# A change to a kernel

A Trainium2 kernel in Tile. Each change is traced through the code before it is run; then its result is given, and at the end why.

## The inputs

The reference program's inputs, by name, type and shape:

~~~text
x: float32 [12500, 256]
src: int32 [200000]
dst: int32 [200000]
L0_gnn_W_pre: float32 [256, 256]
L0_gnn_b_pre: float32 [256]
L0_gnn_W1: float32 [256, 256]
L0_gnn_b1: float32 [256]
L0_gnn_W2: float32 [256, 256]
L0_gnn_b2: float32 [256]
L0_gnn_W_post: float32 [256, 256]
L0_gnn_b_post: float32 [256]
L1_gnn_weight: float32 [256, 256]
L1_gnn_attn_l: float32 [4, 64]
L1_gnn_attn_r: float32 [4, 64]
~~~

## The kernel

This version passes the check below. Parts that the changes do not touch are left out, as marked.

~~~python
from contextlib import ExitStack
import concourse.bass as bass
import concourse.tile as tile
from concourse import mybir
from concourse._compat import with_exitstack
from concourse.masks import make_identity
F32 = mybir.dt.float32
BF16 = mybir.dt.bfloat16
I32 = mybir.dt.int32
AF = mybir.ActivationFunctionType
ALU = mybir.AluOpType
AX = mybir.AxisListType
PSUM = bass.MemoryType.PSUM
DRAM = bass.MemoryType.DRAM
P = 128
# ... lines 16 to 36 left out
):
    nc = tc.nc
    N, D = x.shape
    (E,) = src.shape
    H, C = attn_l.shape
    KC = D // P
    WT = 2
    WN = WT * P
    NW = -(-N // WN)
    NT = NW * WT
    ET = -(-E // P)
    EG = -(-ET // P)
    U = -(-E // (NW * P)) + 2
    assert EG * P >= ET + U and N <= E and D == H * C
    DA = D + 2 * H
    const = ctx.enter_context(tc.tile_pool(name="const", bufs=1))
    work = ctx.enter_context(tc.tile_pool(name="work", bufs=2))
    psum = ctx.enter_context(tc.tile_pool(name="psum", bufs=2, space=PSUM))
    dram = ctx.enter_context(tc.tile_pool(name="dram", bufs=1, space=DRAM))
# ... lines 56 to 61 left out
    nc.gpsimd.iota(iota_n, pattern=[[1, WN]], base=0, channel_multiplier=0,
                   allow_small_or_imprecise_dtypes=True)
    eps = const.tile([P, 1], F32, name="eps")
    nc.vector.memset(eps, EPS)
    src_t = const.tile([P, EG * P], I32, name="src_t")
# ... lines 67 to 71 left out
    rows = const.tile([P, NT, D], F32, name="rows")
# ... lines 73 to 80 left out
    with tc.tile_pool(name="prep", bufs=1) as prep:
        full = E // (P * P)
        whole, rest = divmod(E - full * P * P, P)
        def load_edges(e, pad, name):
# ... lines 85 to 89 left out
            at = full * P * P
# ... lines 91 to 124 left out
        lo = prep.tile([P, EG, NW], F32, name="lo")
        nc.gpsimd.iota(lo, pattern=[[0, EG], [WN, NW]], base=0, channel_multiplier=0,
                       allow_small_or_imprecise_dtypes=True)
        number = prep.tile([P, EG, NW], F32, name="number")
        nc.gpsimd.iota(number, pattern=[[P, EG], [0, NW]], base=0, channel_multiplier=1,
                       allow_small_or_imprecise_dtypes=True)
# ... lines 131 to 136 left out
        ends = prep.tile([P, EG, NW], F32, name="ends")
        nc.vector.scalar_tensor_tensor(ends, number, 1.0, may, op0=ALU.add, op1=ALU.mult)
# ... lines 139 to 154 left out
    with tc.tile_pool(name="deg", bufs=1) as deg:
# ... lines 156 to 168 left out
        B = 16
        for t0 in range(0, ET, B):
            n = min(B, ET - t0)
            hot_p = deg.tile([P, B, P], BF16, name="hot_p", bufs=2)
            hot_t = deg.tile([P, B, NT], BF16, name="hot_t", bufs=2)
# ... lines 174 to 181 left out
        nc.scalar.activation(root, count, AF.Sqrt, bias=1.0)
# ... lines 183 to 229 left out
    def add_edges(table):
        with tc.tile_pool(name="edges", bufs=2) as ep:
            for w in range(NW):
                why = "made on the chip from tile numbers, which are in these bounds"
                first = nc.values_load(bounds[0:1, 0, w:w + 1], min_val=0, max_val=ET - 1,
                                       skip_runtime_bounds_check_because=why)
                end = nc.values_load(bounds[0:1, 1, w:w + 1], min_val=0, max_val=ET,
                                     skip_runtime_bounds_check_because=why)
                with tc.For_i(first, end, U) as t:
# ... lines 239 to 244 left out
                    for j in range(U):
                        got = ep.tile([P, D], F32, name="got", bufs=16)
                        nc.gpsimd.indirect_dma_start(
                            out=got, out_offset=None, in_=table[:],
                            in_offset=bass.IndirectOffsetOnAxis(ap=frm[:, j:j + 1], axis=0))
                        hot = ep.tile([P, WN], F32, name="hot", bufs=4)
# ... lines 251 to 303 left out
        got = work.tile([P, WT, DA], F32, name="xa")
# ... lines 305 to 309 left out
    G = 7
    left = table3[:].rearrange("n (a h) -> (n a) h", h=H)
    with tc.tile_pool(name="att", bufs=2) as ap:
        for t0 in range(0, NT, G):
            g = min(G, NT - t0)
            xa = ap.tile([P, G, DA], F32, name="xg", bufs=3)
            al = ap.tile([P, G, H], F32, name="al", bufs=3)
            for j in range(g):
                nc.gpsimd.indirect_dma_start(
                    out=xa[:, j, :], out_offset=None, in_=table3[:],
                    in_offset=bass.IndirectOffsetOnAxis(ap=dst_i[:, t0 + j:t0 + j + 1], axis=0))
                nc.gpsimd.indirect_dma_start(
                    out=al[:, j, :], out_offset=None, in_=left,
                    in_offset=bass.IndirectOffsetOnAxis(ap=al_i[:, t0 + j:t0 + j + 1], axis=0))
# ... lines 324 to 336 left out
            res = ap.tile([P, G, D], F32, name="res", bufs=3)
            for j in range(g):
# ... lines 339 to 341 left out
                mix = ap.tile([P, C], F32, name="mix")
# ... lines 343 to 372 left out
):
    nc = tc.nc
    N, D = x.shape
    (E,) = src.shape
    H, C = attn_l.shape
    KC = D // P
    J = 14
    CE = J * P
    NCH = -(-E // CE)
    NT = -(-N // P)
    assert D == H * C
    M = 112
    LAG = 96
    OFF = 2 * LAG + P
# ... lines 387 to 390 left out
    DA = D + 2 * H
    DR = D + H
    G = 7
    NG = NT // G
    assert NG * G == NT
    nj = [min(J, -(-(E - c * CE) // P)) for c in range(NCH)]
    complete = [min(max((M * c - LAG) // P, 0), NT) for c in range(NCH)] + [NT]
    assert NCH <= P and complete[NCH - 1] >= NT - 2
    const = ctx.enter_context(tc.tile_pool(name="fconst", bufs=1))
    dram = ctx.enter_context(tc.tile_pool(name="fdram", bufs=1, space=DRAM))
    table1 = dram.tile([NT * P, D1], F32, name="ftable1")
    table2 = dram.tile([NT * P, D], F32, name="ftable2")
    kept_x = dram.tile([NT * P, D], F32, name="kept_x")
    AC = -(-N // CE)
# ... lines 405 to 413 stand in the diff
    iota_w = const.tile([P, P], F32, name="iota_w")
    nc.gpsimd.iota(iota_w, pattern=[[1, P]], base=0, channel_multiplier=0,
                   allow_small_or_imprecise_dtypes=True)
    eps = const.tile([P, 1], F32, name="feps")
    nc.vector.memset(eps, EPS)
    warm = const.tile([P, 1], F32, name="warm")
    nc.scalar.activation(warm, eps, AF.Sqrt)
    src_t = const.tile([P, NCH, J], I32, name="fsrc_t")
    to_t = const.tile([P, NCH, J], F32, name="to_t")
    offs = const.tile([1, NCH], I32, name="offs")
    dinv = const.tile([P, NT], F32, name="fdinv")
# ... lines 425 to 431 stand in the diff
    from_0 = const.tile([P, TW, J], F32, name="from_0")
    keeps = const.tile([NCH, 2], F32, name="keeps")
    counted = const.tile([1, 1], F32, name="fcounted")
    lane = const.tile([P, 1], F32, name="lane")
    nc.gpsimd.iota(lane, pattern=[[0, 1]], base=0, channel_multiplier=1,
                   allow_small_or_imprecise_dtypes=True)
    wf = const.tile([P, KC, D], F32, name="wf")
    bb = const.tile([2, D], F32, name="bb")
    with tc.tile_pool(name="fprep", bufs=1) as prep:
        LB = 16
        R = 2 * LB
        NL = 2 * LAG + P
        L = 7
        c_of = [0, 28, 56, 84, 105, NCH]
        NPT = len(c_of) - 1
        CP = [c_of[k + 1] - c_of[k] for k in range(NPT)]
        Q = [n // L for n in CP]
        I = J * max(Q)
        BLOCK = 4 * max(CP)
        JB = [min(BLOCK // n, J) for n in CP]
        NA = NT * P // LB
        AW = [(n * M + NL) // LB + 2 for n in CP]
        AW = [n + n % 2 for n in AW]
        assert all(n % L == 0 for n in CP) and M % LB == 0 and max(AW) <= 256
        a_of = [max(M * c - LAG, 0) // LB for c in c_of[:-1]]
        w_of = [0] + [((M * c - LAG) // P) // G * G for c in c_of[1:-1]] + [NT]
        last = E - (NCH - 1) * CE
        edges = ExitStack()
        rows_p = edges.enter_context(tc.tile_pool(name="frows", bufs=1))
        def load_edges(e, pad, name):
            t = rows_p.tile([NCH, CE], I32, name=name)
            if last < CE:
                nc.vector.memset(t[:, last:], pad)
            some = (NCH - 1) // 16 * 16
            for c0, c1 in ((0, some), (some, NCH - 1)):
                nc.sync.dma_start(t[c0:c1, :],
                                  e[c0 * CE:c1 * CE].rearrange("(c e) -> c e", e=CE))
# ... lines 469 to 502 left out
        nc.gpsimd.iota(iota_r, pattern=[[1, R], [0, BLOCK]], base=0, channel_multiplier=0,
                       allow_small_or_imprecise_dtypes=True)
# ... lines 505 to 512 left out
        nc.gpsimd.iota(iota_a, pattern=[[0, L], [1, max(AW)]], base=0, channel_multiplier=0,
                       allow_small_or_imprecise_dtypes=True)
        sel = prep.tile([2 * R, P // LB, P], F32, name="sel")
        nc.gpsimd.memset(sel, 0.0)
        for r0, base, keep in ((0, 0, [-1, LB - 1]), (R, LB, [1, -LB])):
# ... lines 518 to 527 left out
        near = rows_p.tile([NCH, CE], F32, name="near_f")
# ... lines 529 to 570 left out
        with tc.tile_pool(name="wpsum", bufs=2, space=PSUM) as psum:
# ... lines 572 to 589 left out
        with tc.tile_pool(name="fpsum", bufs=2, space=PSUM) as psum, \
                tc.tile_pool(name="cpsum", bufs=1, space=PSUM) as cpsum:
# ... lines 592 to 609 left out
            for k, q in enumerate(Q):
                nc.tensor.matmul(pa[:J * q, k, :], low_q[k].rearrange("c j q -> c (j q)"),
                                 by_kl[:, k, :], start=True, stop=True)
                nc.scalar.activation(a_bf[:J * q, k, :], pa[:J * q, k, :], AF.Copy,
                                     scale=1.0 / LB, bias=-float(a_of[k]))
# ... lines 615 to 627 left out
            def stats(g):
                w0 = g * G
# ... lines 630 to 638 left out
            def count_block(k, j0):
                m = min(JB[k], J - j0)
                n, q_n, rows = CP[k], Q[k], J * Q[k]
                hot = prep.tile([P, R * BLOCK], BF16, name="hot_r", bufs=2)
                hot = hot[:, :R * m * n].rearrange("p (r j c) -> p r j c", j=m, c=n)
                near = near_t[:, None, j0:j0 + m, c_of[k]:c_of[k + 1]]
# ... lines 645 to 648 left out
                    parts[k] = cpsum.tile([I, R, L], F32, name="tiles", bufs=2)[:rows]
# ... lines 650 to 655 left out
            def place(k):
                rows, aw = J * Q[k], AW[k]
                tiles = prep.tile([I, R, L], BF16, name="tiles_b", bufs=2)[:rows]
                nc.scalar.activation(tiles, parts[k], AF.Copy)
                hot = prep.tile([I, L * max(AW)], BF16, name="hot_n", bufs=2)
                hot = hot[:rows, :L * aw].rearrange("i (l a) -> i l a", a=aw)
# ... lines 662 to 670 left out
                w0, w1 = w_of[k], w_of[k + 1]
                nw = w1 - w0
# ... lines 673 to 688 left out
            def norms(k):
                w0, w1 = w_of[k], w_of[k + 1]
# ... lines 691 to 695 left out
            def scale(both):
# ... lines 697 to 704 left out
                for i in range(G):
# ... lines 706 to 711 left out
                    else:
                        nc.scalar.activation(h, h, AF.Relu, bias=nb[:, w:w + 1],
                                             scale=sc[:, w:w + 1])
# ... lines 715 to 718 left out
            n_stats, due, late = 1, [], None
# ... lines 720 to 724 left out
            for s, (k, j0) in enumerate(blocks):
# ... lines 726 to 732 left out
                if late is not None:
                    place(late)
                    late = None
                    due.append((s + 2, k - 1 if k and j0 == 0 else k))
                if j0 + JB[k] >= J:
                    late = k
# ... lines 739 to 748 left out
            place(late)
            due.append((len(blocks), late))
            while n_stats < NG or due:
                if to_scale and to_scale[0] + 1 < n_stats:
                    scale(False)
                one_more()
                if due:
                    norms(due.pop(0)[1])
            while to_scale:
                scale(True)
# ... lines 759 to 761 left out
        psum = wpsum.enter_context(tc.tile_pool(name="kpsum", bufs=1, space=PSUM))
# ... lines 763 to 765 left out
        some = prep.tile([P, 1], F32, name="degs")
        nc.vector.tensor_reduce(some, deg, AX.X, ALU.add)
        nc.tensor.transpose(pk[:, 1, :], some, ident)
        nc.vector.tensor_reduce(counted, pk[:, 1, :], AX.X, ALU.add)
        nc.vector.tensor_scalar(counted, counted, float(E + NT * P), None, op0=ALU.is_equal)
        wide = prep.tile([NCH, P], F32, name="wide")
        nc.vector.tensor_copy(wide, base.to_broadcast([NCH, P]))
# ... lines 773 to 779 stand in the diff
        nc.vector.tensor_copy(root_t, pr)
        nc.sync.dma_start(roots, root_t)
        wpsum.close()
    wb = const.tile([P, KC, D], F32, name="fwb")
    wo = const.tile([P, KC, D], F32, name="fwo")
    b2c = const.tile([P, KC], F32, name="fb2c")
    bob = const.tile([P, D], F32, name="fbob")
    wg = const.tile([P, KC, DA], F32, name="fwg")
    def check_chunks(work, psum):
        last = E - (NCH - 1) * CE
        far = work.tile([P, 2, NCH], F32, name="far2", bufs=1)
        nc.vector.tensor_reduce(far[:, 0, :], to_t, AX.X, ALU.min)
        c, (n, r) = NCH - 1, divmod(last, P)
        nc.vector.tensor_reduce(far[:, 1, :c], to_t[:, :c, :], AX.X, ALU.max)
        nc.vector.tensor_reduce(far[:, 1, c:], to_t[:, c, None, :n], AX.X, ALU.max)
        if r:
            nc.vector.tensor_tensor(far[:r, 1, c:], far[:r, 1, c:], to_t[:r, c, n:n + 1], ALU.max)
        pt = psum.tile([P, KC + 1, P], F32, name="fpt", bufs=1)
        for i in range(2):
            nc.tensor.transpose(pt[:NCH, i, :], far[:, i, :], ident)
        ends = work.tile([NCH, 2], F32, name="far_ends", bufs=1)
        nc.vector.tensor_reduce(ends[:, 0:1], pt[:NCH, 0, :], AX.X, ALU.min)
        nc.vector.tensor_reduce(ends[:, 1:2], pt[:NCH, 1, :], AX.X, ALU.max)
        nc.vector.tensor_scalar(ends[:, 0:1], ends[:, 0:1], 0.0, None, op0=ALU.is_ge)
        nc.vector.tensor_tensor(ends[:, 1:2], ends[:, 1:2], keeps[:, 1:2], ALU.is_lt)
        nc.vector.tensor_mul(ends[:, 0:1], ends[:, 0:1], ends[:, 1:2])
        nc.vector.tensor_mul(ends[:, 0:1], ends[:, 0:1], keeps[:, 0:1])
        nc.tensor.transpose(pt[:1, 2, :NCH], ends[:, 0:1], ident[:NCH, :NCH])
        kept = work.tile([1, 1], F32, name="n_kept", bufs=1)
        nc.vector.tensor_reduce(kept, pt[:1, 2, :NCH], AX.X, ALU.add)
        nc.vector.tensor_add(kept, kept, counted)
        nc.vector.tensor_scalar(bad_row, kept, -1.0, float(NCH + 1), op0=ALU.mult, op1=ALU.add)
    def first_chunk():
        n0 = (NT - TW) * P
        for i in range(TW):
            nc.vector.tensor_scalar(from_0[:, i, :], src_t[:, 0, :], float(n0 + i * P), None,
                                    op0=ALU.subtract)
        nc.vector.tensor_scalar(src_0, src_t[:, 0, :], n0 - 1, None, op0=ALU.min)
# ... lines 818 to 823 stand in the diff
        nc.scalar.dma_start(b2c, b2.rearrange("(k p) -> p k", p=P))
        nc.scalar.dma_start(bob, b_post.partition_broadcast(P))
        for i, a in enumerate((attn_r, attn_l)):
            ar = work.tile([P, D], F32, name="far", bufs=1)
            nc.scalar.dma_start(ar, a.rearrange("h c -> (h c)").partition_broadcast(P))
            for k in range(KC):
                prod = work.tile([P, H, C], F32, name="fprod", bufs=1)
                nc.vector.tensor_mul(prod.rearrange("p h c -> p (h c)"), wg[:, k, :D], ar)
                nc.vector.tensor_reduce(wg[:, k, D + i * H:D + (i + 1) * H], prod, AX.X,
                                        ALU.add)
    def convolve(ep, table, stride, width, ahead, with_sum, psum, prepare, finish, lacking=False):
        state = {"w": 0, "n": 0}
        due, taken = [], {}
        new_rows = [max(min(P, NT * P - P * w - BW), 0) for w in range(NT)]
        def at(t, step, fills=None, then=None):
            d = {"t": t, "n": state["n"], "step": step, "fills": fills, "then": then}
            state["n"] += 1
            due.append(d)
            return d
        def do(d):
            if d in due:
                due.remove(d)
                if d["fills"]:
                    if taken.get(d["fills"]) is not None:
                        do(taken[d["fills"]])
                    taken[d["fills"]] = d["then"]
                d["step"](d["t"])
        def run(now=None):
            while due:
                d = min(due, key=lambda d: (d["t"], d["n"]))
# ... lines 854 to 856 left out
        def new_buf():
            buf = work.tile([P, KC, LW_BUF], F32, name="buf", bufs=2)
            sbuf = work.tile([1, LW_BUF], F32, name="sbuf", bufs=2) if with_sum else None
# ... lines 860 to 866 left out
        def turn_sums(rows, i, v):
            for k in range(KC):
                nc.tensor.transpose(v["pt"][:, i * KC + k, :], rows[:, k * P:(k + 1) * P], ident)
            if with_sum:
                nc.tensor.transpose(v["ps"][:, i, :], rows[:, D:D + 1], ident)
        def new_turned(v):
            v["pt"] = psum.tile([P, 2 * KC, P], F32, name="fturn", bufs=1)
            if with_sum:
                v["ps"] = psum.tile([1, 2, P], F32, name="fsum", bufs=1)
        state["buf"], state["at"] = new_buf(), 0
        for n0 in range(0, BW, P):
            v, n = {}, min(P, BW - n0)
            new_turned(v)
            turn_sums(load_rows(n0, n), 0, v)
            nc.vector.tensor_copy(state["buf"][0][:, :, n0:n0 + n], v["pt"][:, :KC, :n])
            if with_sum:
                nc.vector.tensor_copy(state["buf"][1][:, n0:n0 + n], v["ps"][:, 0, :n])
        def ready(w):
            if w < NT:
# ... lines 886 to 897 stand in the diff
                                    to[:, :, None].to_broadcast([P, n, P]), ALU.is_equal)
        def hot_of(c):
            n = nj[c]
            h = ep.tile([P, J, P], F32, name="fhot", bufs=3)
            one_hots(h[:, :n, :], to_0 if lacking and c == 0 else to_t[:, c, :n])
            return h
        def late_sums():
# ... lines 905 to 907 left out
            assert stride == TW * P
            for i in range(TW):
                one_hots(froms[:, :, i * P:(i + 1) * P], from_0[:, i, :])
            px = psum.tile([P, KC, P], F32, name="fpt", bufs=1)
            for i in range(TW):
                for j in range(J):
                    nc.tensor.matmul(px[:, i, :], froms[:, j, i * P:(i + 1) * P], h[:, j, :],
                                     start=(j == 0), stop=(j == J - 1))
            many = work.tile([P, KC, P], F32, name="fz", bufs=2)
            nc.scalar.activation(many, px, AF.Copy)
            return many, [load_rows((NT - TW + i) * P, P) for i in range(TW)]
        def close(c, acc, t):
            sb = work.tile([P, width], F32, name="fsums", bufs=3)
            nc.scalar.activation(sb, acc, AF.Copy)
            v = {}
            near = c + 3 >= NCH
            def turn(_):
                new_turned(v)
                turn_sums(sb, 0, v)
                if complete[c + 1] > state["w"] and state["next"][1] is not None:
                    turn_sums(state["next"][1], 1, v)
            def add(now):
                buf, sbuf = state["buf"]
                off = nc.values_load(offs[0:1, c:c + 1], engines=(mybir.EngineType.DVE,),
                                     min_val=0, max_val=OFF,
                                     skip_runtime_bounds_check_because="clamped on the chip")
# ... lines 934 to 940 left out
            def shift(now):
# ... lines 942 to 945 left out
                pre, rows = state["next"]
                steps = finish(w, buf[:, :, a:a + P], sbuf[:, a:a + P] if with_sum else None, pre,
# ... lines 948 to 978 left out
        tiles = [(c, j) for c in range(NCH) for j in range(nj[c])]
        hots = {0: hot_of(0)}
        assert KC == TW
        for t, (c, j) in enumerate(tiles):
# ... lines 983 to 987 left out
            some = lacking and c == 0
            nc.gpsimd.indirect_dma_start(
                out=got, out_offset=None, in_=table[:(NT - TW) * P, :] if some else table[:],
                in_offset=bass.IndirectOffsetOnAxis(
                    ap=src_0[:, j:j + 1] if some else src_t[:, c, j:j + 1], axis=0))
            if j == 2 and some:
                late = late_sums()
            if j == (5 if some else 2) and c + 1 < NCH:
                hots[c + 1] = hot_of(c + 1)
            nc.tensor.matmul(acc, hots[c][:, j, :], got[:, :width], start=(j == 0),
                             stop=(j == nj[c] - 1 and not some))
            if some and j == nj[c] - 1:
                for i in range(TW):
                    nc.tensor.matmul(acc, late[0][:, i, :], late[1][i], start=False,
# ... lines 1002 to 1006 left out
    def in_psum(psum, w, name, shape, other, other_shape, bufs=1):
        if w + 1 < NT:
            return psum.tile(shape, F32, name=name, bufs=1)
        return psum.tile(other_shape, F32, name=other, bufs=bufs)
    def fills(w, name):
        return name if w + 1 < NT else name + "_last"
    def prepare1(work, w):
        fs = work.tile([2, P], F32, name="fins", bufs=4)
        nc.sync.dma_start(fs[1:2, :], root_t[w:w + 1, :])
        return fs
    def finish1(work, psum, w, buf, sbuf, fs):
        nc.vector.tensor_copy(fs[:1, :], sbuf[:, :P])
        v = {}
        def d():
            po = v["po"] = in_psum(psum, w, "fpo", [P, D], "facc", [P, D + 1], 3)[:, :D]
            for k in range(KC):
                nc.tensor.matmul(po, buf[:, k, :P], wf[:, k, :], start=(k == 0), stop=False)
            nc.tensor.matmul(po, fs, bb, start=False, stop=True)
        def e():
            o = work.tile([P, D], F32, name="fo", bufs=3)
            nc.scalar.activation(o, v["po"], AF.Relu, scale=dinv2[:, w:w + 1])
            nc.scalar.dma_start(table2[w * P:(w + 1) * P, :], o)
# ... lines 1029 to 1044 stand in the diff
        convolve(ep, table1, D1, D + 1, 4, True, psum, lambda w: prepare1(work, w),
                 lambda w, b, s, pre, _: finish1(work, psum, w, b, s, pre))
    def prepare2(work, w):
        n = min(P, N - w * P)
        rb = work.tile([P, P], F32, name="rb", bufs=3)
        nc.sync.dma_start(rb, roots[w:w + 1, :].rearrange("a p -> (a p)").partition_broadcast(P))
        xb = work.tile([P, D], F32, name="fxb", bufs=3)
# ... lines 1052 to 1055 left out
    def finish2(work, psum, w, buf, pre, bias):
        v = {"root": pre[0], "x": pre[1]}
        def d():
            pz = in_psum(psum, w, "fpz", [P, D], "facc", [P, D], 2)
# ... lines 1060 to 1064 left out
        def e():
            y = work.tile([P, KC, P], F32, name="fy", bufs=1)
            for m in range(KC):
                nc.vector.scalar_tensor_tensor(y[:, m, :], v["root"], b2c[:, m:m + 1],
                                               v["pz"][:, m, :], op0=ALU.mult, op1=ALU.add)
            v["z"] = work.tile([P, KC, P], F32, name="fz", bufs=2)
            nc.scalar.activation(v["z"], y, AF.Relu)
            nc.vector.tensor_add(v["x"], v["x"], bias)
        def f():
            po = v["po"] = in_psum(psum, w, "fpo", [P, D], "facc", [P, D], 2)
            for m in range(KC):
                nc.tensor.matmul(po, v["z"][:, m, :], wo[:, m, :], start=(m == 0),
                                 stop=(m == KC - 1))
        def g():
            x2 = v["x2"] = work.tile([P, D], F32, name="fx2", bufs=3)
            nc.vector.scalar_tensor_tensor(x2, v["po"], dinv[:, w:w + 1], v["x"],
                                           op0=ALU.mult, op1=ALU.add)
# ... lines 1082 to 1087 left out
            nc.scalar.activation(v["sc"], mv[:, 1:2], AF.Sqrt, bias=eps)
        def h():
            nc.vector.reciprocal(v["sc"], v["sc"])
            v["nb"] = work.tile([P, 1], F32, name="nb2")
            nc.vector.scalar_tensor_tensor(v["nb"], v["mv"][:, 0:1], -1.0, v["sc"],
                                           op0=ALU.mult, op1=ALU.mult)
            v["h"] = work.tile([P, D], F32, name="h2")
            nc.scalar.activation(v["h"], v["x2"], AF.Relu, bias=v["nb"], scale=v["sc"])
        def i():
            pt = v["pt2"] = in_psum(psum, w, "fpt", [P, KC, P], "fturn", [P, 2 * KC, P])
            for k in range(KC):
                nc.tensor.transpose(pt[:, k, :], v["h"][:, k * P:(k + 1) * P], ident)
        def k():
            v["ht"] = work.tile([P, KC, P], F32, name="ht2")
# ... lines 1102 to 1137 stand in the diff
        to_all = pool.tile([P, CE], I32, name="to_all", bufs=bufs)
        nc.sync.dma_start(to_all, dst[c * CE:(c + 1) * CE].partition_broadcast(P))
        return to_all
    def turn_hots(pool, c, to_all, bufs):
# ... lines 1142 to 1249 stand in the diff
                nc.sync.dma_start(out[n0:n0 + k * P, :].rearrange("(c p) d -> p c d", p=P),
                                  res[:, :k, :])
# ... lines 1252 to 1263 stand in the diff
        bad = flag.tile([1, 1], I32, name="bad")
        with ExitStack() as ctx:
            with tc.manual_schedule():
                fast_path(ctx, tc, bad, *args)
        n_bad = nc.values_load(bad[0:1, 0:1], min_val=0, max_val=1 << 20,
                               skip_runtime_bounds_check_because="a count of chunks")
        with tc.If(n_bad > 0):
            with ExitStack() as ctx:
                general_path(ctx, tc, *args)
_INS = ['x', 'src', 'dst', 'L0_gnn_W_pre', 'L0_gnn_b_pre', 'L0_gnn_W1', 'L0_gnn_b1', 'L0_gnn_W2',
# ... lines 1274 to 1276 left out
def kernel(**inputs):
# ... lines 1278 to 1282 left out
    for name in _INS:
        a = _np.ascontiguousarray(inputs[name])
        arrays[f"in_{name}_dram"] = a
        args.append(nc.dram_tensor(f"in_{name}_dram", a.shape, mybir.dt.from_np(a.dtype), kind="ExternalInput").ap())
    for i, (shape, dtype) in enumerate(_OUTS):
        dt = mybir.dt.from_np(_np.dtype(dtype))
        args.append(nc.dram_tensor(f"out_{i}_dram", shape, dt, kind="ExternalOutput").ap())
# ... lines 1290 to 1293 left out
~~~

## The check

Each version is built for the chip and then run in the instruction-level simulator with its race detector on. The run must end, and the outputs must be finite and agree with the reference within bounds. A version can fail by a data race, a semaphore race, a deadlock, NaN or inf, wrong values, a read of memory that it has not written, or a refusal by the build. The simulator fills memory that was never written with NaN and refuses most reads of bytes that still belong to an earlier tile. Tile gives a tile its slot at its first write; tiles of one tag take their slots in the order in which the code first writes them, while other ready work may be reordered; a deadlock over slots is found when the kernel is built. The race detector takes semaphore waits and drains, with what follows from them, as order. Queue order serves between TensorE's matmuls and transposes, except in the row-tile case below; on another engine it does not order a compute instruction's write after an earlier compute instruction's read, whatever the distance. It also counts as data races, when nothing orders them, two engines on one PSUM bank and 32-partition quadrant, reads included; two matmuls from different row tiles of one tiling mode into one bank and quadrant; and two Pool instructions in which different Q7 cores both read or both write the same 16 partitions, the cores being counted from each operand's start partition. A wait on an engine's compute instruction covers its earlier compute instructions. Most reads of SBUF or PSUM bytes last written under another tensor's name are refused, padding included.

## Change 1, to the kernel above

~~~diff
--- before.py
+++ after.py
@@ -405,9 +405,10 @@
     XW = (M * (AC - 1) + OFF + P - 1) // P + 1
     assert AC * J == NT and AC * CE <= E and XW < NT
     table_r = dram.tile([XW * P, DR], F32, name="table_r")
-    table_l = dram.tile([NT * P, H], F32, name="table_l")
-    LW = 3
-    table_e = dram.tile([NT * P, H], F32, name="table_e")
+    lo_rows = dram.tile([NT, P], BF16, name="lo_rows")
+    STAGES = [(0, 18), (18, 36), (36, 54), (54, 72), (72, 84)]
+    LATE = STAGES[-1][1]
+    NL_W = NT - LATE
     roots = dram.tile([NT, P], F32, name="roots")
     ident = const.tile([P, P], F32, name="fident")
     make_identity(nc, ident)
@@ -425,7 +426,8 @@
     dinv2 = const.tile([P, NT], F32, name="fdinv2")
     root_t = const.tile([NT, P], F32, name="root_t")
     base_b = const.tile([P, NCH], F32, name="base_b")
-    row_i = const.tile([P, AC], I32, name="row_i")
+    base_i = const.tile([1, AC], I32, name="base_i")
+    hi_t = const.tile([P, NT], F32, name="hi_t")
     TW = 2
     src_0 = const.tile([P, J], I32, name="src_0")
     to_0 = const.tile([P, J], F32, name="to_0")
@@ -773,7 +775,7 @@
         pb = psum.tile([P, NCH], F32, name="fb")
         nc.tensor.matmul(pb, wide, ident[:NCH, :NCH], start=True, stop=True)
         nc.vector.tensor_copy(base_b, pb)
-        nc.vector.tensor_scalar(row_i, base_b[:, :AC], lane, float(XW * P - 1), op0=ALU.add,
+        nc.vector.tensor_scalar(base_i, base_b[0:1, :AC], 0.0, float((XW - 1) * P), op0=ALU.max,
                                 op1=ALU.min)
         pr = psum.tile([NT, P], F32, name="fr")
         nc.tensor.transpose(pr, root, ident)
@@ -818,6 +820,17 @@
         nc.vector.tensor_scalar(to_0, from_0[:, 0, :], 0.0, float(NOWHERE), op0=ALU.is_ge,
                                 op1=ALU.mult)
         nc.vector.tensor_add(to_0, to_0, to_t[:, 0, :])
+    def split_sources(work):
+        r = work.tile([NT, P], I32, name="lo_r", bufs=1)
+        nc.sync.dma_start(r, src[:NT * P].rearrange("(t p) -> t p", p=P))
+        nc.vector.tensor_scalar(r, r, P - 1, None, op0=ALU.bitwise_and)
+        lo = work.tile([NT, P], BF16, name="lo_b", bufs=1)
+        nc.vector.tensor_copy(lo, r)
+        nc.sync.dma_start(lo_rows, lo)
+        h = work.tile([P, NT], I32, name="hi_i", bufs=1)
+        nc.vector.tensor_scalar(h, src_t[:, :AC, :].rearrange("p c j -> p (c j)"),
+                                P.bit_length() - 1, None, op0=ALU.arith_shift_right)
+        nc.vector.tensor_copy(hi_t, h)
     def load_late(work):
         for t, w in ((wb, w2), (wo, w_post), (wg[:, :, :D], w_gat)):
             nc.scalar.dma_start(t, w.rearrange("(k p) n -> p k n", p=P))
@@ -886,12 +899,14 @@
                 n = new_rows[w]
                 state["next"] = prepare(w), load_rows(P * w + BW, n) if n else None
         ready(0)
-        const_p = psum.tile([P, P if with_sum else P + D], F32, name="iota_p", bufs=1)
+        const_p = psum.tile([P, P if with_sum else P + D + 1], F32, name="iota_p", bufs=1)
         iota_p = const_p[:, :P]
         nc.vector.tensor_copy(iota_p, iota_w)
         if not with_sum:
-            state["bias"] = const_p[:, P:]
+            state["bias"] = const_p[:, P:P + D]
             nc.vector.tensor_copy(state["bias"], bob)
+            in_banks["iota"], in_banks["lane"] = iota_p, const_p[:, P + D:]
+            nc.vector.tensor_copy(in_banks["lane"], lane)
         def one_hots(h, to):
             n = to.shape[1]
             nc.vector.tensor_tensor(h, iota_p[:, None, :].to_broadcast([P, n, P]),
@@ -1029,16 +1044,18 @@
             if w == 0:
                 load_late(work)
                 first_chunk()
+                split_sources(work)
                 check_chunks(work, psum)
         return [(6, d, fills(w, "fpo")), (10, e, None)]
     ap = ctx.enter_context(tc.tile_pool(name="fatt", bufs=2))
     rows = [ap.tile([P, DR], F32, name="rows", bufs=AC) for c in range(AC)]
     EARLY = 2
     FROM = 40
-    assert J % G == 0 and FROM > XW + 2 and FROM + J < NT - LW
-    lates = {w: ap.tile([P, DA], F32, name="fxl", bufs=LW) for w in range(NT - LW, NT)}
-    early = [ap.tile([P, G, DR], F32, name="fxe", bufs=J // G) for g in range(J // G)]
-    hot_l = [ap.tile([P, CE], F32, name="hot_l", bufs=LW) for i in range(LW)]
+    assert J % G == 0 and FROM > XW + 18 and FROM + J < NT
+    early = [ap.tile([P, G, D], F32, name="fxe", bufs=J // G) for g in range(J // G)]
+    l_all = ap.tile([P, NT, H], F32, name="l_all", bufs=1)
+    al = ap.tile([P, NT, H], F32, name="al_all", bufs=1)
+    in_banks = {}
     with tc.tile_pool(name="psum1", bufs=1, space=PSUM) as psum, \
             tc.tile_pool(name="edges1", bufs=1) as ep, \
             tc.tile_pool(name="fwork1", bufs=2) as work:
@@ -1102,36 +1119,38 @@
             nc.scalar.activation(v["ht"], v["pt2"][:, :KC, :], AF.Copy)
         d0 = 0 if w < XW else DR
         def q():
-            px = in_psum(psum, w, "fpx", [P, DA], "iota_p", [P, P + D])
-            px = v["px"] = px[:, d0:] if w + 1 < NT else px[:, :H]
+            px = in_psum(psum, w, "fpx", [P, 512], "iota_p", [P, P + D + 1])
+            px = v["px"] = px[:, :DA - d0]
             for k in range(KC):
                 nc.tensor.matmul(px, v["ht"][:, k, :], wg[:, k, d0:],
                                  start=(k == 0), stop=(k == KC - 1))
         def r():
-            if w < NT - LW:
-                xa = work.tile([P, DA], F32, name="fxa")
-            else:
-                xa = lates[w]
-            nc.scalar.activation(xa[:, d0:], v["px"], AF.Copy)
-            nc.scalar.dma_start(table_l[w * P:(w + 1) * P, :], xa[:, DR:])
-            if w < NT - LW:
-                nc.scalar.dma_start(table_e[w * P:(w + 1) * P, :], xa[:, DR:])
             if w < XW:
-                nc.scalar.dma_start(table_r[w * P:(w + 1) * P, :], xa[:, :DR])
+                xa = work.tile([P, DR], F32, name="fxa", bufs=1)
+                nc.scalar.activation(xa, v["px"][:, :DR], AF.Copy)
+                nc.scalar.dma_start(table_r[w * P:(w + 1) * P, :], xa)
+            nc.scalar.activation(l_all[:, w, :], v["px"][:, DR - d0:], AF.Copy)
         steps = [(6, d, fills(w, "fpz")), (8, e, None), (12, f, fills(w, "fpo")), (14, g, None),
                  (16, h, None), (20, i, fills(w, "fpt")), (22, k, None),
                  (26, q, fills(w, "fpx")), (28, r, None)]
         t = w - FROM
         if 0 <= t < J:
-            if t == 0:
-                own_rows(0)
             def ends():
-                px = v["ends"] = in_psum(psum, w, "fpx", [P, DA], None, None)[:, :DR]
-                nc.tensor.matmul(px, hot_t[0][:, t * P:(t + 1) * P], rows[0], start=True,
+                px = v["ends"] = in_psum(psum, w, "fpx", [P, 512], None, None)[:, :D]
+                nc.tensor.matmul(px, hot_t[0][:, t * P:(t + 1) * P], rows[0][:, :D], start=True,
                                  stop=True)
             def copied():
                 nc.scalar.activation(early[t // G][:, t % G, :], v["ends"], AF.Copy)
             steps += [(32, ends, "fpx"), (34, copied, None)]
+        o = steps[-1][0] + 2
+        if w == XW + 2:
+            steps.append((o, own_rows, None))
+            steps.append((o + 2, next_hot, None))
+        for _ in range(0 if w < XW + 4 else 1 if w < STAGES[-2][1] + 1 else 2):
+            if todo and todo[0][0] <= w:
+                _, product, taken = todo.pop(0)
+                steps += [(o, lambda f=product: f(psum), "fpx"), (o + 2, lambda f=taken: f(work), None)]
+                o += 4
         return steps
     hot_t = {}
     def load_ends(pool, c, bufs):
@@ -1142,108 +1161,171 @@
         hot_t[c] = pool.tile([P, CE], F32, name="hot_t", bufs=bufs)
         nc.vector.tensor_scalar(hot_t[c], to_all, base_b[:, c:c + 1], lane,
                                 op0=ALU.subtract, op1=ALU.is_equal)
-    def own_rows(c):
-        nc.gpsimd.indirect_dma_start(
-            out=rows[c], out_offset=None, in_=table_r[:],
-            in_offset=bass.IndirectOffsetOnAxis(ap=row_i[:, c:c + 1], axis=0))
+    def own_rows():
+        for c in range(AC):
+            at = nc.values_load(base_i[0:1, c:c + 1], engines=(mybir.EngineType.SP,), min_val=0,
+                                max_val=(XW - 1) * P,
+                                skip_runtime_bounds_check_because="clamped on the chip")
+            nc.sync.dma_start(rows[c], table_r[bass.ds(at, P), :])
+    hot_of, coming, todo = {}, [], []
+    def load_lo(pool, c, bufs):
+        lo = pool.tile([P, CE], BF16, name="lo_all", bufs=bufs)
+        nc.sync.dma_start(lo, lo_rows[c * J:(c + 1) * J, :].rearrange("t p -> (t p)")
+                          .partition_broadcast(P))
+        return lo
+    def next_hot():
+        if not coming:
+            return
+        key, row = coming.pop(0)
+        hot = hot_of[key] = ap.tile([P, CE], F32, name="hot_s", bufs=2)
+        s, c = key
+        nc.vector.scalar_tensor_tensor(hot, row[0], base_b[:, c:c + 1] if s == "ends" else 0.0,
+                                       in_banks["lane"].to_broadcast([P, CE]),
+                                       op0=ALU.subtract, op1=ALU.is_equal)
+        if coming:
+            coming[0][1].append(coming[0][1].pop()())
+    def stage_parts(work):
+        def ends_part(c):
+            z = {}
+            def product(psum):
+                z["p"] = psum.tile([P, 512], F32, name="fpx", bufs=1)[:, :J * H]
+                z["p"] = z["p"].rearrange("p (t h) -> p t h", h=H)
+                for j in range(J):
+                    nc.tensor.matmul(z["p"][:, j, :], hot_of["ends", c][:, j * P:(j + 1) * P],
+                                     rows[c][:, D:], start=True, stop=True)
+            def taken(work):
+                nc.scalar.activation(al[:, c * J:(c + 1) * J, :], z["p"], AF.Copy)
+                next_hot()
+            return XW + 4, product, taken
+        def al_part(s, c, b):
+            w0, w1 = STAGES[s]
+            nw, t0, z = w1 - w0, c * J + b * G, {}
+            def product(psum):
+                z["p"] = psum.tile([P, 512], F32, name="fpx", bufs=1)[:, :G * nw * H]
+                z["p"] = z["p"].rearrange("p (t w h) -> p t w h", t=G, h=H)
+                for i in range(G):
+                    j = b * G + i
+                    nc.tensor.matmul(z["p"][:, i, :, :], hot_of[s, c][:, j * P:(j + 1) * P],
+                                     l_all[:, w0:w1, :], start=True, stop=True)
+            def taken(work):
+                add_picked(work, z["p"], w0, w1, t0, in_banks["iota"])
+                if b == 0 or (s, c) == (len(STAGES) - 1, AC - 1):
+                    next_hot()
+            return w1 + 1, product, taken
+        todo.extend(ends_part(c) for c in range(AC))
+        todo.extend(al_part(s, c, b) for s in range(len(STAGES)) for c in range(AC)
+                    for b in range(J // G))
+        for s in ["ends"] + list(range(len(STAGES))) + ["late"]:
+            for c in range(AC if s != "late" else 2):
+                coming.append(((s, c), [(lambda c=c: load_ends(work, c, 1)) if s == "ends" else
+                                        (lambda c=c: load_lo(work, c, 1))]))
+        coming[0][1].append(coming[0][1].pop()())
+    def add_picked(pool, z, w0, w1, t0, iota):
+        n, nw = z.shape[1], w1 - w0
+        mask = pool.tile([P, G, max(b - a for a, b in STAGES)], F32, name="fmask", bufs=1)
+        mask = mask[:, :n, :nw]
+        nc.vector.tensor_tensor(mask, iota[:, None, w0:w1].to_broadcast([P, n, nw]),
+                                hi_t[:, t0:t0 + n, None].to_broadcast([P, n, nw]), ALU.is_equal)
+        nc.vector.tensor_tensor(z, z, mask[:, :, :, None].to_broadcast([P, n, nw, H]), ALU.mult)
+        some = pool.tile([P, G, H], F32, name="fsome", bufs=1)[:, :n, :]
+        nc.vector.tensor_reduce(some, z.rearrange("p t w h -> p t h w"), AX.X, ALU.add)
+        o = al[:, t0:t0 + n, :]
+        nc.vector.tensor_add(o, o, some)
     with tc.tile_pool(name="psum2", bufs=1, space=PSUM) as psum, \
             tc.tile_pool(name="edges2", bufs=1) as ep, \
             tc.tile_pool(name="fwork2", bufs=2) as work:
         for c in range(EARLY):
             turn_hots(ap, c, load_ends(work, c, 1), EARLY)
-        none = work.tile([P, LW, H], F32, name="none", bufs=1)
-        nc.vector.memset(none, 0.0)
-        nc.sync.dma_start(table_e[(NT - LW) * P:, :].rearrange("(w p) h -> p w h", p=P), none)
-        from_all = work.tile([P, CE], I32, name="to_all", bufs=1)
-        nc.sync.dma_start(from_all, src[:CE].partition_broadcast(P))
-        for i in range(LW):
-            nc.vector.tensor_scalar(hot_l[i], from_all, float((NT - LW + i) * P), lane,
-                                    op0=ALU.subtract, op1=ALU.is_equal)
+        stage_parts(work)
         convolve(ep, table2, D, D, 4, False, psum, lambda w: prepare2(work, w),
                  lambda w, b, s, pre, bias: finish2(work, psum, w, b, pre, bias), True)
-        for c in range(1, AC):
-            own_rows(c)
     with tc.tile_pool(name="fmixes", bufs=2) as mp, \
             tc.tile_pool(name="apsum", bufs=1, space=PSUM) as psum:
-        late = {c: load_ends(mp, c, 3) for c in range(EARLY, EARLY + 3)}
+        late = {c: load_ends(mp, c, 2) for c in range(EARLY, EARLY + 2)}
+        los = {c: load_lo(mp, c, 2) for c in range(2, 4)}
+        assert not todo and not coming
+        hot_a = {c: hot_of["late", c] for c in range(2)}
         def turn_late(c):
             if c in late:
-                turn_hots(mp, c, late[c], 3)
-                if c + 3 < AC:
-                    late[c + 3] = load_ends(mp, c + 3, 3)
-        ends, kept = {}, {}
+                turn_hots(ap, c, late[c], EARLY)
+                if c + 2 < AC:
+                    late[c + 2] = load_ends(mp, c + 2, 2)
+        def turn_lo(c):
+            if c in los:
+                hot_a[c] = mp.tile([P, CE], F32, name="hot_a", bufs=2)
+                nc.vector.tensor_scalar(hot_a[c], los[c], lane, None, op0=ALU.is_equal)
+                if c + 2 < AC:
+                    los[c + 2] = load_lo(mp, c + 2, 2)
+        ends, kept, shares = {}, {}, {}
         groups = [(t, G) for t in range(0, NT - G, G)] + [(NT - G, 4), (NT - 3, 3)]
-        assert G == 7 and J % G == 0
+        batches = [(0, 4), (4, 8), (8, 12), (12, 15)]
+        assert G == 7 and J % G == 0 and len(groups) == batches[-1][1]
         def keep(g):
             t0, n = groups[g]
             kept[g] = mp.tile([P, G, D], F32, name="fxr", bufs=3)
             nc.sync.dma_start(kept[g][:, :n, :], kept_x[t0 * P:(t0 + n) * P, :].rearrange(
                 "(c p) d -> p c d", p=P))
-        def missing(g):
-            px = psum.tile([P, G, H], F32, name="lacks", bufs=1)
-            for i in range(G):
-                t = groups[g][0] + i
-                for k in range(LW):
-                    nc.tensor.matmul(px[:, i, :], hot_l[k][:, t * P:(t + 1) * P],
-                                     lates[NT - LW + k][:, DR:], start=(k == 0),
-                                     stop=(k == LW - 1))
-            return px
         def ends_of(g):
             t0, n = groups[g]
             if t0 < J:
                 ends[g] = early[g]
-                if g + 1 == J // G:
-                    turn_late(1)
                 return
-            xa = ends[g] = mp.tile([P, G, DR], F32, name="fxg", bufs=4)
+            xa = ends[g] = mp.tile([P, G, D], F32, name="fxg", bufs=6)
             for i in range(n):
                 c, j = divmod(t0 + i, J)
-                if j == 0:
-                    turn_late(c + 1)
-                px = psum.tile([P, DR], F32, name="fends", bufs=2)
-                nc.tensor.matmul(px, hot_t[c][:, j * P:(j + 1) * P], rows[c], start=True,
+                px = psum.tile([P, D], F32, name="fends", bufs=2)
+                nc.tensor.matmul(px, hot_t[c][:, j * P:(j + 1) * P], rows[c][:, :D], start=True,
                                  stop=True)
                 nc.scalar.activation(xa[:, i, :], px, AF.Copy)
-        def mix(g):
-            (t0, n), xa, xr = groups[g], ends.pop(g)[:, :groups[g][1], :], kept.pop(g)
-            xr = xr[:, :n, :]
-            al = mp.tile([P, G, H], F32, name="fal", bufs=4)
+        def late_al(g):
+            t0, n = groups[g]
+            z = psum.tile([P, G * NL_W * H], F32, name="flate", bufs=2)[:, :n * NL_W * H]
+            z = z.rearrange("p (t w h) -> p t w h", t=n, h=H)
             for i in range(n):
                 c, j = divmod(t0 + i, J)
-                nc.gpsimd.indirect_dma_start(
-                    out=al[:, i, :], out_offset=None, in_=(table_l if c else table_e)[:],
-                    in_offset=bass.IndirectOffsetOnAxis(ap=src_t[:, c, j:j + 1], axis=0))
-            s = mp.tile([P, G, H], F32, name="fs")[:, :n, :]
-            nc.vector.tensor_add(s, al[:, :n, :], xa[:, :, D:])
-            if t0 < J:
-                nc.vector.tensor_add(s, s, missing(g))
+                nc.tensor.matmul(z[:, i, :, :], hot_a[c][:, j * P:(j + 1) * P],
+                                 l_all[:, LATE:, :], start=True, stop=True)
+            add_picked(mp, z, LATE, NT, t0, iota_w)
+        def softmax(b):
+            t0 = groups[batches[b][0]][0]
+            n = min(4 * G, NT - t0)
+            s = al[:, t0:t0 + n, :]
             nc.vector.scalar_tensor_tensor(s, s, SLOPE, s, op0=ALU.mult, op1=ALU.max)
-            m = mp.tile([P, G], F32, name="fm")[:, :n]
+            m = mp.tile([P, 4 * G], F32, name="fm")[:, :n]
             nc.vector.tensor_reduce(m, s, AX.X, ALU.max)
             nc.vector.tensor_sub(s, s, m[:, :, None].to_broadcast([P, n, H]))
             nc.scalar.activation(s, s, AF.Exp)
             nc.vector.tensor_reduce(m, s, AX.X, ALU.add)
             nc.vector.reciprocal(m, m)
-            share = psum.tile([P, G, H], F32, name="share", bufs=1)[:, :n, :]
-            nc.vector.tensor_mul(share, s, m[:, :, None].to_broadcast([P, n, H]))
-            xh = xa[:, :, :D].rearrange("p g (h c) -> p g h c", h=H)
-            h2 = H // 2
-            near = mp.tile([P, h2, G, C], F32, name="near")[:, :, :n, :]
+            nc.vector.tensor_mul(s, s, m[:, :, None].to_broadcast([P, n, H]))
+        h2 = H // 2
+        def shared(g):
+            (t0, n), xa = groups[g], ends[g]
+            near = shares[g] = mp.tile([P, h2, G, C], F32, name="near", bufs=2)
+            for i in range(n):
+                for h in range(h2):
+                    nc.scalar.activation(near[:, h, i, :], xa[:, i, h * C:(h + 1) * C], AF.Copy,
+                                         scale=al[:, t0 + i, h:h + 1])
+        def mix(g):
+            (t0, n), xa, xr = groups[g], ends.pop(g)[:, :groups[g][1], :], kept.pop(g)
+            near, xr = shares.pop(g)[:, :, :n, :], xr[:, :n, :]
+            share = psum.tile([P, G, h2], F32, name="share", bufs=1)[:, :n, :]
+            nc.vector.tensor_copy(share, al[:, t0:t0 + n, h2:])
             far = psum.tile([P, h2, 512], F32, name="far", bufs=1)
             far = far[:, :, :n * C].rearrange("p h (g c) -> p h g c", c=C)
-            for v, o in ((near, 0), (far, h2)):
-                nc.vector.tensor_mul(v.rearrange("p h g c -> p g h c"), xh[:, :, o:o + h2, :],
-                                     share[:, :, o:o + h2, None].to_broadcast([P, n, h2, C]))
+            nc.vector.tensor_mul(far.rearrange("p h g c -> p g h c"),
+                                 xa[:, :, h2 * C:].rearrange("p g (h c) -> p g h c", h=h2),
+                                 share[:, :, :, None].to_broadcast([P, n, h2, C]))
             some = mp.tile([P, G, C], F32, name="some")[:, :n, :]
             nc.vector.tensor_add(some, near[:, 0], far[:, 0])
             more = psum.tile([P, G, C], F32, name="more", bufs=1)[:, :n, :]
             nc.vector.tensor_add(more, near[:, 1], far[:, 1])
-            mixed = psum.tile([P, G, C], F32, name="fmix", bufs=1)[:, :n, :]
+            mixed = mp.tile([P, G, C], F32, name="fmix")[:, :n, :]
             nc.vector.tensor_add(mixed, some, more)
             res = mp.tile([P, G, D], F32, name="fres", bufs=2)[:, :n, :]
-            nc.vector.tensor_add(res.rearrange("p g (h c) -> p g h c", h=H),
-                                 xr.rearrange("p g (h c) -> p g h c", h=H),
-                                 mixed[:, :, None, :].to_broadcast([P, n, H, C]))
+            nc.gpsimd.tensor_tensor(res.rearrange("p g (h c) -> p g h c", h=H),
+                                    xr.rearrange("p g (h c) -> p g h c", h=H),
+                                    mixed[:, :, None, :].to_broadcast([P, n, H, C]), ALU.add)
             n0, n1 = t0 * P, min((t0 + n) * P, N)
             k, r = divmod(n1 - n0, P)
             if k:
@@ -1252,12 +1334,37 @@
             if r:
                 nc.sync.dma_start(out[n0 + k * P:n1, :], res[:r, k, :])
         assert H == 4
-        for g in range(len(groups) + 2):
-            if g < len(groups):
-                keep(g)
-                ends_of(g)
-            if g >= 2:
-                mix(g - 2)
+        NG1 = len(groups)
+        for g in range(3):
+            keep(g)
+        for g in range(4):
+            late_al(g)
+            ends_of(g)
+        softmax(0)
+        for c in range(2, 4):
+            turn_late(c)
+            turn_lo(c)
+        for g in range(4, 8):
+            ends_of(g)
+        shared(0)
+        for g in range(NG1):
+            if g + 1 < NG1:
+                shared(g + 1) if g + 1 not in [b[0] for b in batches] else None
+            mix(g)
+            if g + 3 < NG1:
+                keep(g + 3)
+            if g + 4 < NG1:
+                late_al(g + 4)
+                if g % 2:
+                    turn_lo(g // 2 + 4)
+            for b in range(1, len(batches)):
+                if g + 1 == batches[b][0]:
+                    softmax(b)
+                    shared(g + 1)
+            if g >= 2 and g + 6 < NG1:
+                if g % 2 == 0:
+                    turn_late(g // 2 + 3)
+                ends_of(g + 6)
 def kernel_body(tc, *args):
     nc = tc.nc
     with tc.tile_pool(name="flag", bufs=1) as flag:
~~~

### Trace

1. The hunks in order.
   - DRAM: `table_l` and `table_e` go, `lo_rows` [NT, P] BF16 and `STAGES` come.
   - Consts: `row_i` becomes `base_i` [1, AC] I32, `hi_t` [P, NT] is added, and `base_i` is clamped to 0..(XW-1)*P.
   - `split_sources` writes `lo_rows` and `hi_t`.
   - `const_p` gains one column for `lane`, and `in_banks` holds views of it.
   - `ap` pool: `lates` and `hot_l` go, `l_all` and `al_all` come, `early` narrows to D.
   - `finish2`: `fpx` is [P, 512], `r` writes `l_all`, and the extra steps are `own_rows`, `next_hot` and the `todo` parts.
   - `own_rows` becomes SP dynamic loads. The new functions are `load_lo`, `next_hot`, `stage_parts` and `add_picked`.
   - Tail: `late_al`, `softmax(b)` and `shared` are new, `mix` is rewritten with a Pool add, and the loop order is new.

2. Constants. `KC == TW` gives D=256; H=4, C=64, DR=260, DA=264. `len(groups) == 15` with `AC*J == NT` gives NT=98, AC=7, NL_W=14. The divisibility by L and `complete[NCH-1] >= 96` give NCH=112. XW = (672+320+127)//128+1 = 9. `FROM > XW + 18` is 40>27, and 54<98. The asserts hold.

3. PSUM in `psum2`. `iota_p` is 385*4=1540 B, one bank. `fpx` is 2048 B, one bank. Neither grows past the bank it had. `apsum`: `fends` 2, `flate` (1568 B) 2, `share` 1, `far` 2, `more` 1, which is 8 banks. `fmix` moved to SBUF, so this fits exactly.

4. SBUF in the tail is near the limit, so bytes are added.
   - `mp`: `to_all` 14336, `lo_all` 7168, `hot_a` 14336, `fxr` 21504, `fxg` 43008, `near` 7168, `some` 3584, `fmix` 3584, `fres` 14336, small 896; 129920.
   - `ap`: rows 7*1056=7392, early 14336, `l_all` and `al` 3136, `hot_t` 14336, `hot_s` 14336; 53536.
   - Consts: `src_t` and `to_t` 12544, four weights 8256, the rest about 6200; about 27000.
   - The sum is about 210500, against about 208 KiB by the Trainium skill's SBUF page. About 2.4 KB remains. Unseen const tiles could eat into it, but the printed ones fit. In `psum2`, `lo_all` adds 3584 while `ap` loses about 7 KB.

5. Do all parts run, and early enough? `todo` holds 7 ends parts and 5*7*2=70 stage parts. Ends parts are due at 13, one per w: w=13..19. Stage 0 is due at 19: w=20..33. Stage 1: 37..50. Stage 2: 55..68. Stage 3 is due at 73, two per w: 73..79. Stage 4 is due at 85: 85..91. Nothing is left at w=97, so `assert not todo and not coming` holds on the `todo` side.

6. Could a part touch `const_p` after w=97's `q` has taken the `iota_p` slot? The last part belongs to w=91, at offset 36. w=91 completes about five chunks (70 tiles) before w=97. `state["bias"]` is read by `e`, which comes before `q` in the steps. Every reader therefore precedes the takeover.

7. `next_hot` count. `coming` has 7+35+2=44 entries. Calls: one at w=11, 7 from ends, 35 from b==0, one from the last b==1, which is 44. With two `hot_s` slots, (0,0) b=0 `taken` writes hot (0,1) in the other slot while b=1 still uses (0,0). (0,1) b=0 `taken` reuses (0,0)'s slot after its last matmul. At the end, (4,6) b=0 makes late 0 and b=1 makes late 1 over (4,6). `to_all` and `lo_all` with one buffer are loaded only after `row[0]` was read. No slot cycle arises.

8. Are `rows` and `l_all` written before they are read? `own_rows` runs at w=11+30; w=8's `r` wrote the last of `table_r` at +28 of an earlier w. Its range is at most 1024+128=1152=XW*P. The ends parts start at w=13+30, and `ends` at w=40. Stage s reads `l_all[:, w0:w1]` from w1+1 at +30, after w1-1's `r`. For w<9 px is 264 wide and `DR - d0` is 260; for the others it is 4 wide from column 0. Both match.

9. `fpx` sharing: `q` 26/28, `ends` 32/34, parts 30/32, or 36/38 behind `ends`, or 30..36 where two run. The next w comes at least 14 tiles later, with `q` at 40 or more. The product carries `"fpx"` as its fill. The pairing lines 948 to 978 are left out, but the tuples have the form of the old ones.

10. Operand rules. A stage output is 18*4*7=504 columns, inside a bank; each matmul has `start=True` on disjoint columns and none accumulates, so the cleared bits do no harm. `tensor_tensor(z, z, mask)` reads PSUM and SBUF. The mask reads `iota` (PSUM) and `hi_t`; in the tail it reads `iota_w` and `hi_t`, both from partition 0. `next_hot` reads SBUF and the PSUM lane. In `mix`, `far` takes `xa` and PSUM `share`, and `mixed` takes `some` and PSUM `more`. The Pool add takes `xr`, `mixed` and `res`, all SBUF. VectorE never has two PSUM tensor inputs, as the Trainium skill's PSUM page demands. Patterns have at most three free dimensions.

11. Values. `lo` = src & 127 (exact in BF16), and `hi_t` = src >> 7. `hot[lane, e]` picks `l_all[lo, w]`, and the mask keeps w == hi. Stages cover 0..84 and the tail 84..98. `al` starts as `rows[c][:, D:]`, the attn_r part, written for all 98 tiles by the ends parts before any add. Tile t = c*J+j matches `src_t` and the contiguous `lo_rows`. The base clamp leaves the 0..992 range alone, so it agrees with `base_b` in `hot_t`. Padding rows of w=97 entered matmuls through `lates` as well, and here come from the same full-width product.

12. Tail slots.
   - `ends_of(2..7)` fills six `fxg` slots. At g=2, `mix(2)` is coded before `ends_of(8)`; the same holds up to g=8 with group 14.
   - `hot_t`: chunk 2 replaces 0, and 3 replaces 1 after groups 2 and 3. At g=2 `turn_late(4)` replaces 2 after groups 4 and 5; then 5 at g=4 and 6 at g=6.
   - `hot_a`: g=1 makes 4 after `late_al(5)`, g=3 makes 5, g=5 makes 6 after `late_al(9)`. `late_al(12)` at g=8 uses 6.
   - Softmax: b=1 at g=3 after `late_al(7)`, b=2 at g=7 after `late_al(11)`, b=3 at g=11 with n=14, after `late_al(14)` at g=10.
   - `near` has two slots, with `shared(g+1)` ahead of `mix(g)`; `fxr` has three, with `keep(g+3)` after `mix(g)`. All freeing readers come earlier in code.

13. Names: `hot_of` is a dict outside and a function local to `convolve`; the scopes do not meet. The removed `table_l`, `table_e`, `row_i` and `LW` have no printed reader left.

14. Weighing. No fault was followed to an end. The riskiest new access is the late use of `const_p` through `in_banks`, closed by w=91 being the last w with a part. The tight SBUF sum and the integer-shift forms in `split_sources` leave some doubt. The forecast is that the version should pass.

Verdict before the run: it passes the check (chance of passing: 80 in 100).

### Result

The version passed the check. It also gave the right result on a Trainium2 chip.

## Why change 1 passed

A near version deadlocked:

~~~text
DeadlockException: Deadlock detected!
Tile fxg_25134 (needed by I-25137, InstActivation from kernel.py::1279) is waiting for a slot of tag 'fxg' (without tag= or offset=, a tile's tag is its name) of pool 'fmixes' (bufs=6); all of that tag's slots are held by fxg_24901, fxg_24937, fxg_24983, fxg_25005, fxg_25027, fxg_25049.
Tile fends_25141 (needed by I-25142, InstMatmult from kernel.py::1277) is waiting for a slot of tag 'fends' (without tag= or offset=, a tile's tag is its name) of pool 'apsum' (bufs=2); all of that tag's slots are held by fends_25135, fends_25138.
[cut]
~~~

From that version to this one:

~~~diff
--- before.py
+++ after.py
@@ -1362,8 +1362,8 @@
                     softmax(b)
                     shared(g + 1)
-            if g + 8 < NG1:
+            if g >= 2 and g + 6 < NG1:
                 if g % 2 == 0:
-                    turn_late(g // 2 + 4)
-                ends_of(g + 8)
+                    turn_late(g // 2 + 3)
+                ends_of(g + 6)
 def kernel_body(tc, *args):
     nc = tc.nc
~~~

The tightest place is the order of `ends_of` in the tail loop, on the six slots of `fxg`. Groups 0 and 1 use `early`, so `ends_of(2)` to `ends_of(7)` take all six slots before the loop. Group 2's slot is free only after `shared(2)` and `mix(2)` have read it.

The near version called `ends_of(g + 8)` from g=0, with groups 2 to 7 all unread. The code writes `shared(2)` at g=1 and `mix(2)` at g=2. The copy of group 8 is an activation, and so are the copies in `shared`. Likely that blocked copy stands ahead of `shared(2)` in the scheduled order, so the slot never frees.

The message fits. `fxg_25134` waits for six holders. `fends_25135` and `fends_25138` hold both `fends` slots, because `nc.scalar.activation(xa[:, i, :], px, AF.Copy)` cannot drain them, and the third product waits at `fends_25141`. The message names no reader of group 2.

Here `if g >= 2 and g + 6 < NG1` places `ends_of(8)` at g=2, after `mix(2)`, and `ends_of(14)` at g=8, after `mix(8)`. Every refill follows the last reader of the slot it takes. The deciding rule comes from the message: a tile waits while all slots of its tag are held. The build enforces it.

The trace in hindsight. Step 12 decided it: six `fxg` slots, with `mix(2)` before `ends_of(8)`. Step 14 ranked `const_p` as riskier.

- Step 2: the two conditions "give NCH=112"; 119 and 126 meet them too.
- Step 6: "about five chunks (70 tiles)"; with NCH=112, `complete` gives closes 105 and 111, six chunks.
- Step 9: "at least 14 tiles later"; windows 96 and 97 both complete at the last close.
- Step 12: "`shared(g+1)` ahead of `mix(g)`"; at g=3, 7 and 11 it follows `mix(g)` and `softmax`.

None changes the outcome. The pass settles the space doubt of step 4, which guessed the unseen consts, the shift forms, and step 9's pairing, whose deciding lines are left out.

To carry over. When a change fills a pool tag's slots ahead of a loop under `tc.manual_schedule()`, count the tiles held at the first refill, and check that the last reader of the slot it needs, and whatever feeds that reader, is coded before the refill.
